# A change to a kernel

A Trainium2 kernel in raw Bass. Each change is traced through the code before it is run; then its result is given, and at the end why.

## The inputs

From the reference program:

~~~python
kernel_name = 'mk_xattn_seq_d1_seqx_r8_4beb77'
~~~

The reference program's inputs, by name, type and shape:

~~~text
x: float32 [16, 64, 128]
ctx_1024: float32 [16, 64, 128]
L0_xattn_sa_wq: float32 [128, 128]
L0_xattn_sa_bq: float32 [128]
L0_xattn_sa_wk: float32 [128, 128]
L0_xattn_sa_bk: float32 [128]
L0_xattn_sa_wv: float32 [128, 128]
L0_xattn_sa_bv: float32 [128]
L0_xattn_sa_wo: float32 [128, 128]
L0_xattn_sa_bo: float32 [128]
L0_xattn_ca_wq: float32 [128, 128]
L0_xattn_ca_bq: float32 [128]
L0_xattn_ca_wk: float32 [128, 128]
L0_xattn_ca_bk: float32 [128]
L0_xattn_ca_wv: float32 [128, 128]
L0_xattn_ca_bv: float32 [128]
L0_xattn_ca_wo: float32 [128, 128]
L0_xattn_ca_bo: float32 [128]
L0_xattn_ln1_g: float32 [128]
L0_xattn_ln1_b: float32 [128]
L0_xattn_ln2_g: float32 [128]
L0_xattn_ln2_b: float32 [128]
L0_xattn_ln3_g: float32 [128]
L0_xattn_ln3_b: float32 [128]
L0_xattn_router_w: float32 [128, 8]
L0_xattn_router_b: float32 [8]
L0_xattn_e_w1: float32 [8, 128, 512]
L0_xattn_e_b1: float32 [8, 512]
L0_xattn_e_w2: float32 [8, 512, 128]
L0_xattn_e_b2: float32 [8, 128]
~~~

## The kernel

This version passes the check below. Parts that the changes do not touch are left out, as marked.

~~~python
from contextlib import ExitStack
import concourse.bass as bass
from concourse import mybir
F32 = mybir.dt.float32
F32R = mybir.dt.float32r
BF16 = mybir.dt.bfloat16
ALU = mybir.AluOpType
ACT = mybir.ActivationFunctionType
AX = mybir.AxisListType
P = 128
D = 128
SEQ = 64
HEADS = 16
HD = D // HEADS
EPS = 1e-5
MASKED = -1e30
def build_decoder_layer(nc, x, ctx, sa, ca, ln, router_w, router_b, w1, b1, w2, b2, out):
    NSEQ = x.shape[0]
    TILES = NSEQ * SEQ // P
    UNITS = 2 * TILES
    E, _, FF = w1.shape
    FC = FF // P
    CH = 512
    CHUNKS = TILES * P // CH
    TPC = CH // P
    STEPS = CHUNKS * E
    SCALE = float(HD) ** -0.5
# ... lines 28 to 34 stand in the diff
    w1_v = w1.rearrange("e d f -> d e f")
    w2_v = w2.rearrange("e (k p) d -> p e k d", p=P)
    att = [sa, ca]
    with ExitStack() as stack:
        def sb(name, shape, dt=F32):
            return stack.enter_context(nc.sbuf_tensor(name, shape, dt))
        def ps(name, shape):
            return stack.enter_context(nc.psum_tensor(name, shape, F32))
        def sem(name):
            return stack.enter_context(nc.semaphore(name))
        scores_ps = ps("scores_ps", [P, 2, 2, 512])
        probsT_ps = ps("probsT_ps", [P, 2, 512])
        act_ps = ps("act_ps", [P, 512])
        dve_ps = ps("dve_ps", [P, 512])
        LOGITS = 256
# ... lines 50 to 54 left out
        NB1 = E * FC
        bias_rows = sb("bias_rows", [NB1 + E, D])
        bias_cols = sb("bias_cols", [P, NB1 + E])
        col = {n: sb(f"col_{n}", [D, 1]) for n in ["bq0", "bk0", "bq1", "bk1", "g0", "b0", "g1", "b1"]}
        bc = {n: sb(f"bc_{n}", [P, D]) for n in ["bv0", "bv1", "bo0", "bo1", "g0", "b0", "g2", "b2"]}
        rb_bc = sb("rb_bc", [P, E])
        rw_sb = sb("rw_sb", [D, E])
        select = sb("select", [2 * E, E, P], F32R)
        ident = sb("ident", [P, P])
# ... lines 64 to 67 left out
        rank = sb("rank", [P, E])
        w1_raw = sb("w1_raw", [D, 2, FF])
        w1_hi = sb("w1_hi", [D, E, FF], F32R)
        w1_lo = sb("w1_lo", [D, E, FF], F32R)
        y2T_hi = sb("y2T_hi", [P, TILES * P], F32R)
        y2T_lo = sb("y2T_lo", [P, TILES * P], F32R)
# ... lines 74 to 91 left out
        r_one = sb("r_one", [P, 8, TILES])
        gate = sb("gate", [P, TILES, E])
        gate_parts = sb("gate_parts", [P, TILES, 2, E], F32R)
# ... lines 95 to 102 left out
        h_hi, h_lo = (sb(n, [P, 2 * FC, CH], F32R) for n in ("h_hi", "h_lo"))
        gate_rows = sb("gate_rows", [2 * E, TILES * P], F32R)
        h_raw = probs[:].rearrange("p s (n t) -> p (s n) t", t=CH)
        acc = probsT[:, 0]
        term = probsT[:, 1].rearrange("p (n t) -> p n t", n=2)
        gate_all = yT[:, 0].rearrange("p (n t) -> p n t", n=2)[:, :, 0:CH]
        r_buf = vals[:, 0].rearrange("p t h v -> p (t h v)")[:, 0:9 * TILES * E].rearrange(
# ... lines 110 to 116 left out
        src_in = [[sem(f"src_in{a}{i}") for i in range(2)] for a in range(2)]
        w_in = {k: sem(f"w_in_{k[1]}{k[0]}") for k in wqkvo}
        col_in = {k: sem(f"col_in_{k}") for k in col if k[0:2] in ("bq", "bk")}
        bv_in = [sem(f"bv_in{a}") for a in range(2)]
        lnp_in, bo0_in, bias_in, small_in, bias_done = (
            sem("lnp_in"), sem("bo0_in"), sem("bias_in"), sem("small_in"), sem("bias_done"))
        biasT_ready = sem("biasT_ready")
        keys_in = [sem(f"keys_in{s}") for s in range(4)]
        w1_in = [sem(f"w1_in{e}") for e in range(E)]
        w2_in = [sem(f"w2_in{e}") for e in range(E)]
        zeroed, vals_zeroed = sem("zeroed"), [sem(f"vals_zeroed{a}") for a in range(2)]
        consts = sem("consts")
        pro_ready, pro_act, pro_dve = sem("pro_ready"), sem("pro_act"), sem("pro_dve")
        spread_act, spread_dve = sem("spread_act"), sem("spread_dve")
        q_ready, q_used = sem("q_ready"), sem("q_used")
        scores_ready, max_ready, shifted = sem("scores_ready"), sem("max_ready"), sem("shifted")
        probs_ready, probsT_ready, probsT_copied = sem("probs_ready"), sem("probsT_ready"), sem("probsT_copied")
        pv_ready, weighed_ready, weighedT_ready = sem("pv_ready"), sem("weighed_ready"), sem("weighedT_ready")
        rsum_ready, mixed_ready = sem("rsum_ready"), sem("mixed_ready")
        mixedT_ready, mixedT_used = sem("mixedT_ready"), sem("mixedT_used")
        proj_ready, summed_ready, stats_ready = sem("proj_ready"), sem("summed_ready"), sem("stats_ready")
        mv_ready, veps_ready, rstd_ready = sem("mv_ready"), sem("veps_ready"), sem("rstd_ready")
        xn_ready, xnT_ready, yT_ready = sem("xn_ready"), sem("xnT_ready"), sem("yT_ready")
# ... lines 140 to 147 stand in the diff
        gate_cast, select_ready, normed_ready, term_ready, accT_ready, accT_used = sem("gate_cast"), sem("select_ready"), sem("normed_ready"), sem("term_ready"), sem("accT_ready"), sem("accT_used")
        up_ready, gelu_ready, down_ready, acc_ready = sem("up_ready"), sem("gelu_ready"), sem("down_ready"), sem("acc_ready")
        l3chain, ve3_ready, rstd3_ready, y_ready, stored = (
            sem("l3chain"), sem("ve3_ready"), sem("rstd3_ready"), [sem(f"y_ready{p}") for p in range(CHUNKS + 1)], sem("stored"))
        chain_g = sem("chain_g")
# ... lines 153 to 156 left out
        OPENING = [n for n, o in enumerate(side) if o[4] is None]
        def side_bank(n):
            if side[n][4] is not None:
                return scores_ps[:, (side[n][4] + 1) % 2, 0, :]
            return scores_ps[:, n // 2, n % 2, :] if n < 4 else probsT_ps[:, n - 4, :]
# ... lines 162 to 164 left out
        def product(what, a, part):
            return next(n for n, o in enumerate(side) if o[:3] == (what, a, part))
        def side_of(rnd):
            return next((n for n, o in enumerate(side) if o[4] == rnd), None)
        B1_ROUND = TILES + 4
        ACT_HEADS = 6
        PARTS = [(c * TPC, TPC) for c in range(CHUNKS - 1)] + [(TILES - TPC, TPC // 2), (TILES - TPC // 2, TPC // 2)]
# ... lines 172 to 177 stand in the diff
            half = TILES // 2
            def column(n, v):
                return sp.dma_start(col[n][:], v.rearrange("(d a) -> d a", a=1))
            def load_w(a, n):
                sp.dma_start(wqkvo[a, n][:], att[a]["w" + n]).then_inc(w_in[a, n], 16)
            def load_src(a, i):
                dst, src = ((x_sb, x_tok), (ctx_sb, ctx_tok))[a]
                sp.dma_start(dst[:, i * half:(i + 1) * half, :], src[:, i * half:(i + 1) * half, :]).then_inc(src_in[a][i], 16)
# ... lines 186 to 199 left out
            def spread_keys(s):
# ... lines 201 to 204 left out
                if s >= 2:
                    sp.wait_ge(scores_ready, (s - 1) * TPC)
                for h in range(HEADS):
                    r = slice(h * HD, (h + 1) * HD)
# ... lines 209 to 247 left out
        def _(act):
# ... lines 249 to 260 left out
            def q_copy(u):
# ... lines 262 to 266 left out
                nc.scalar.activation(qT[:, u % 2, :], act_ps[:, 0:P], ACT.Identity,
                                     bias=col[f"bq{a}"][:]).then_inc(q_used, 1)
# ... lines 269 to 277 left out
            def mixedT_copy(t):
                u = t - 3
                if 0 <= u < UNITS:
                    act.wait_ge(mixedT_ready, u + 1)
                    if u >= 2:
                        act.wait_ge(proj_ready, u - 1)
                    nc.scalar.copy(mixedT[:, u % 2, :], act_ps[:, 0:P]).then_inc(mixedT_used, 1)
            def yT_copy(t):
                u = t - 4
                if u >= 0:
                    n, tile = u // TILES, u % TILES
                    act.wait_ge(xnT_ready, u + 1)
                    if u == 0:
                        act.wait_ge(lnp_in, 16 * 7)
                    nc.scalar.activation(yT[:, n, tile * P:(tile + 1) * P], act_ps[:, 0:P], ACT.Identity,
                                         bias=col[f"b{n}"][:], scale=col[f"g{n}"][:]).then_inc(yT_ready, 1)
            def weighed_copy(t):
                u = t - 2
                if 0 <= u < UNITS:
                    act.wait_ge(pv_ready, u + 1)
                    if u >= 2:
                        act.wait_ge(weighedT_ready, u - 1)
                    elif u == 0:
                        act.wait_ge(select_ready, 1)
                    nc.scalar.copy(weighed[:, u % 2, :], scores_ps[:, (t + 1) % 2, 1, :]).then_inc(weighed_ready, 1)
            def queries(t):
                if t + 1 < UNITS:
                    q_copy(t + 1)
                if t == B1_ROUND:
                    act.wait_ge(biasT_ready, 1)
                    nc.scalar.copy(bias_cols[:], act_ps[:, 128:128 + NB1 + E]).then_inc(bias_done, 1)
            def probsT_copy(t):
                u = t - 1
                if 0 <= u < UNITS:
                    if u >= 2:
                        act.wait_ge(pv_ready, u - 1)
                    for half in range(2):
                        act.wait_ge(probsT_ready, 2 * u + half + 1)
                        nc.scalar.copy(probsT[:, u % 2, half * 512:half * 512 + 512],
                                       probsT_ps[:, half, :]).then_inc(probsT_copied, 1)
# ... lines 318 to 320 left out
            def exponentials(t):
                if t < UNITS:
                    act.wait_ge(shifted, t + 1)
                    nc.scalar.activation(probs[:, t % 2, :], probs[:, t % 2, :], ACT.Exp,
                                         scale=SCALE).then_inc(probs_ready, 1)
            def w1_leading(t):
                e = t - 2
                if 0 <= e < E:
                    act.wait_ge(w1_in[e], 16)
                    nc.scalar.copy(w1_hi[:, e, :], w1_raw[:, e % 2, :]).then_inc(w1_hi_ready, 1)
                e = t - 3 * TPC
                if 0 <= e < E:
# ... lines 333 to 339 stand in the diff
                queries(t)
                probsT_copy(t)
# ... lines 342 to 379 stand in the diff
            src_sb = [x_sb, ctx_sb]
            def side_product(n):
                what, a, part, who, rnd = side[n]
                bank = side_bank(n)
                if what == "T":
                    pe.wait_ge(src_in[a][part], 16)
                    for j in range(4):
                        mm = nc.tensor.transpose(bank[:, j * P:(j + 1) * P], src_sb[a][:, part * 4 + j, :], ident[:])
                elif what == "K":
# ... lines 389 to 391 left out
                    mm = nc.tensor.matmul(bank, wqkvo[a, "k"][:], srcT[:, a, part * 512:part * 512 + 512],
                                          start=True, stop=True)
                else:
# ... lines 395 to 397 left out
                    for j in range(4):
                        b = part * 4 + j
                        for r in range(2):
                            mm = nc.tensor.matmul(bank[r * SEQ:(r + 1) * SEQ, j * D:(j + 1) * D],
                                                  srcT[:, a, b * SEQ:(b + 1) * SEQ], wqkvo[a, "v"][:],
                                                  start=True, stop=True)
                mm.then_inc(pro_ready, 1)
            def q_product(u):
# ... lines 406 to 412 left out
                else:
                    pe.wait_ge(yT_ready, tile + 1)
                    rhs = yT[:, 0, tile * P:(tile + 1) * P]
                nc.tensor.matmul(act_ps[:, 0:P], wqkvo[a, "q"][:], rhs, start=True, stop=True).then_inc(q_ready, 1)
# ... lines 417 to 423 left out
            def scores(t, half):
                if t >= UNITS:
                    return
                slot = t % 2
# ... lines 428 to 447 left out
                for b in range(2):
                    mm = nc.tensor.matmul(
# ... lines 450 to 454 left out
            def mixed_transpose(t):
                u, w = t - 4, t - 3
                if 0 <= w < UNITS:
                    pe.wait_ge(mixed_ready, w + 1)
                    if u - 1 >= 0:
                        pe.wait_ge(yT_ready, u)
                    nc.tensor.transpose(act_ps[:, 0:P], mixed[:, w % 2, :], ident[:]).then_inc(mixedT_ready, 1)
            def project(t):
                w = t - 3
                if 0 <= w < UNITS:
                    pe.wait_ge(mixedT_used, w + 1)
                    pe.wait_ge(w_in[w // TILES, "o"], 16)
                    nc.tensor.matmul(dve_ps[:, 0:D], mixedT[:, w % 2, :], wqkvo[w // TILES, "o"][:],
                                     start=True, stop=True).then_inc(proj_ready, 1)
            def xn_transpose(t):
                u = t - 4
                if u >= 0:
                    pe.wait_ge(xn_ready, u + 1)
                    nc.tensor.transpose(act_ps[:, 0:P], xn[:, u % 2, :], ident[:]).then_inc(xnT_ready, 1)
# ... lines 474 to 481 left out
            def weigh(t):
                v, other = t - 2, (t + 1) % 2
                if 0 <= v < UNITS:
                    a, tile = v // TILES, v % TILES
                    pe.wait_ge(probsT_copied, 2 * v + 2)
                    pe.wait_ge(pro_dve, read_count(product("V", a, tile // 2))[1])
                    pe.wait_ge(shifted, min(t, UNITS))
                    for hp in range(HP):
                        r = (hp % 2) * SEQ
                        mm = nc.tensor.matmul(
                            scores_ps[r:r + VW, other, 1, (hp // 2) * P:(hp // 2 + 1) * P],
                            vals[:, a, tile, hp, :], probsT[:, v % 2, hp * P:(hp + 1) * P], start=True, stop=True)
                    mm.then_inc(pv_ready, 1)
            def queries(t):
                u, w = t - 4, t - 3
                if t + 1 < UNITS:
                    if u >= 0:
                        pe.wait_ge(yT_ready, u + 1)
                    elif w >= 0:
                        pe.wait_ge(mixedT_used, w + 1)
                    if t == B1_ROUND:
                        pe.wait_ge(bias_in, 16 * 2)
                        nc.tensor.transpose(act_ps[:, 128:128 + NB1 + E], bias_rows[:],
                                            ident[0:NB1 + E, 0:NB1 + E]).then_inc(biasT_ready, 1)
                    q_product(t + 1)
            def probs_transpose(t):
                p = t - 1
                if 0 <= p < UNITS:
                    pe.wait_ge(probs_ready, p + 1)
                    for half in range(2):
                        if p >= 1:
                            pe.wait_ge(probsT_copied, 2 * p - 1 + half)
                        else:
                            pe.wait_ge(*read_count(OPENING[4 + half]))
                        for j in range(4):
                            hp = half * 4 + j
                            mm = nc.tensor.transpose(probsT_ps[:, half, j * P:(j + 1) * P],
                                                     probs[:, p % 2, hp * P:(hp + 1) * P], ident[:])
                        mm.then_inc(probsT_ready, 1)
            def logits(t):
                u = t - 4
                if u >= TILES:
                    tile = u % TILES
                    if u == TILES:
                        pe.wait_ge(small_in, 16 * 4)
                        pe.wait_ge(bias_done, 1)
                    pe.wait_ge(yT_ready, u + 1)
                    if t + 1 < UNITS:
# ... lines 530 to 536 stand in the diff
                if 0 <= v < UNITS:
                    pe.wait_ge(weighed_ready, v + 1)
                    if w >= 0:
                        pe.wait_ge(summed_ready, w + 1)
# ... lines 541 to 547 stand in the diff
                project(t)
                xn_transpose(t)
                side_stage(t)
# ... lines 551 to 572 stand in the diff
                if g >= 2:
                    pe.wait_ge(term_ready, g - 1)
                if g == E + 1:
                    pe.wait_ge(accT_used, 1)
                halves = 2 if g == STEPS - 1 else 1
                for half in range(halves):
                    t = slice(half * CH // 2, (half + 1) * CH // 2) if halves == 2 else slice(0, CH)
                    if half == 1:
                        pe.wait_ge(term_ready, g)
                    for k in range(FC):
                        n = g * FC + k
                        pe.wait_ge(h_lo_ready, n + 1)
                        for i, (w, h) in enumerate(((w2_hi, h_hi), (w2_lo, h_hi), (w2_hi, h_lo))):
# ... lines 586 to 596 stand in the diff
                i, n = PARTS[p]
                pe.wait_ge(acc_ready, {LATE: STEPS + 1, LATE - 1: STEPS}.get(p, (p + 1) * E))
                for j in range(n):
# ... lines 600 to 619 stand in the diff
            transpose_sum(2)
        @block.vector
        def _(dve):
            def side_read(n):
                what, a, part, who, _ = side[n]
# ... lines 625 to 632 left out
                for par in range(2):
                    r = slice(par * SEQ, (par + 1) * SEQ)
                    for b in range(2):
                        src = side_bank(n)[r, :].rearrange("p (t b h r d) -> p t b h r d", t=2, b=2, h=HP, r=2)[:, :, b, :, par, :]
                        bias = bc[f"bv{a}"][r, :].rearrange("p (h r d) -> p h r d", h=HP, r=2)[:, :, par, :]
                        bias = bias.unsqueeze(1).broadcast_to((SEQ, 2, HP, HD))
                        c = (b * 2 + par) * HD
                        ins = nc.vector.tensor_tensor(vals[r, a, part * 2:part * 2 + 2, :, c:c + HD], src, bias, ALU.add)
# ... lines 641 to 650 left out
            for h in range(ACT_HEADS, HEADS):
                nc.vector.tensor_scalar(keys_bd[:, 0, :, h, :], keysT[:, 0, 0:8, :], own_head[:, h:h + 1], None,
                                        ALU.mult).then_inc(spread_dve, 1)
            side_read(4)
            side_read(5)
            def residual(t):
                w = t - 3
                if 0 <= w < UNITS:
                    n, tile = w // TILES, w % TILES
                    dve.wait_ge(proj_ready, w + 1)
                    if w == 0:
                        dve.wait_ge(res0_ready, 1)
                    if n == 1:
                        dve.wait_ge(res_ready, tile + 1)
                    nc.vector.tensor_tensor(summed[:, w % 2, :], dve_ps[:, 0:D], res[:, n, tile, :],
                                            ALU.add).then_inc(summed_ready, 1)
                    dve.wait_ge(summed_ready, w + 1)
                    nc.vector.bn_stats(stats[:, w % 2, :], summed[:, w % 2, :]).then_inc(stats_ready, 1)
                    dve.wait_ge(stats_ready, w + 1)
                    nc.vector.bn_aggr(mv[:, w % 2, :], stats[:, w % 2, :]).then_inc(mv_ready, 1)
                    dve.wait_ge(mv_ready, w + 1)
                    nc.vector.tensor_scalar(veps[:, w % 2:w % 2 + 1], mv[:, w % 2, 1:2], EPS, None,
                                            ALU.add).then_inc(veps_ready, 1)
# ... lines 674 to 682 left out
            def shift(t):
                if t < UNITS:
# ... lines 685 to 687 left out
                    nc.vector.tensor_tensor(
                        probs[:, t % 2, :].rearrange("p (h k) -> p h k", k=SEQ),
                        scores_ps[:, t % 2].rearrange("p a (h k) -> p (a h) k", k=SEQ),
                        top[:, t % 2, :].unsqueeze(2).broadcast_to((P, HEADS, SEQ)), ALU.subtract).then_inc(shifted, 1)
            def normalise(t):
                w = t - 3
                if 0 <= w < UNITS:
                    dve.wait_ge(rstd_ready, w + 1)
                    if w >= 2:
                        dve.wait_ge(xnT_ready, w - 1)
                        dve.wait_ge(gx_ready, min(w - 1, TILES))
                    nc.vector.tensor_scalar(xn[:, w % 2, :], summed[:, w % 2, :], mv[:, w % 2, 0:1],
                                            rstd[:, w % 2:w % 2 + 1], ALU.subtract, ALU.mult).then_inc(xn_ready, 1)
            def mix(t):
                u = t - 2
                if 0 <= u < UNITS:
                    dve.wait_ge(weighedT_ready, u + 1)
                    wt = dve_ps[:].rearrange("p (h x) -> p h x", x=SEQ)
                    nc.vector.reciprocal(rsum[:, u % 2, :].rearrange("p (h r) -> p h r", r=2),
                                         wt[:, :, 4 * HD:4 * HD + 2]).then_inc(rsum_ready, 1)
                    dve.wait_ge(rsum_ready, u + 1)
                    if u >= 2:
                        dve.wait_ge(mixedT_ready, u - 1)
                    for b in range(2):
                        q = slice(b * SEQ, (b + 1) * SEQ)
                        ins = nc.vector.tensor_tensor(
                            mixed[q, u % 2, :].rearrange("p (h r d) -> p h r d", h=HP, r=2),
                            wt[q, :, b * 2 * HD:(b + 1) * 2 * HD].rearrange("p h (r d) -> p h r d", r=2),
# ... lines 716 to 722 stand in the diff
                shift(t)
                mix(t)
                if t == 1:
                    zero_vals(1)
                normalise(t)
            count = [0]
            def link(ins):
                count[0] += 1
# ... lines 731 to 780 stand in the diff
                halves = 2 if g == STEPS - 1 else 1
                if e > 0:
                    dve.wait_ge(acc_ready, g)
                for half in range(halves):
                    w = CH // halves
                    t = slice(half * w, (half + 1) * w)
                    tok = slice(c * CH + half * w, c * CH + (half + 1) * w)
                    dve.wait_ge(down_ready, g + half + 1)
                    nc.vector.scalar_tensor_tensor(term[:, g % 2, t], probsT_ps[:, (g + half) % 2, t],
                                                   bias_cols[:, NB1 + e:NB1 + e + 1], gate_all[:, g % 2, t],
                                                   ALU.add, ALU.mult).then_inc(term_ready, 1)
                    dve.wait_ge(term_ready, g + half + 1)
                    nc.vector.tensor_tensor(acc[:, tok], term[:, g % 2, t], (yT[:, 1] if e == 0 else acc)[:, tok],
                                            ALU.add).then_inc(acc_ready, 1)
# ... lines 795 to 798 left out
            def statistics(p):
# ... lines 800 to 812 left out
                nc.vector.tensor_scalar(ve3[:, i0:i0 + n], mv3[:, i0:i0 + n, 1], EPS, None, ALU.add).then_inc(ve3_ready, 1)
                return z
            def apply(p, z):
                i0, n = PARTS[p]
                s = slice(i0, i0 + n)
                dve.wait_ge(rstd3_ready, p + 1)
                for j in range(n):
                    nc.vector.tensor_scalar(normed[:, i0 + j, :], z[:, j, :], mv3[:, i0 + j, 0:1], rstd3[:, i0 + j:i0 + j + 1],
                                            ALU.subtract, ALU.mult).then_inc(normed_ready, 1)
                if p == LATE:
                    dve.wait_ge(normed_ready, i0 + n)
                    link3(nc.vector.tensor_tensor(normed[:, s], normed[:, s],
                                                  bc["g2"][:].unsqueeze(1).broadcast_to((P, n, D)), ALU.mult))
# ... lines 826 to 835 stand in the diff
                    apply(0, z0)
            add_expert(STEPS - 1)
            z1 = statistics(1)
            z2 = statistics(2)
            apply(1, z1)
            apply(2, z2)
        @block.gpsimd
        def _(pool):
            gc = [0]
            def link(ins):
                gc[0] += 1
                ins.then_inc(chain_g, 1)
                pool.wait_ge(chain_g, gc[0])
            link(nc.gpsimd.memset(own_head[:], 1.0))
            link(nc.gpsimd.affine_select(out=own_head[:], in_=own_head[:], compare_op=ALU.is_ge, fill=0.0, base=0,
# ... lines 851 to 854 left out
            link(nc.gpsimd.memset(ident[:], 0.0))
            nc.gpsimd.affine_select(out=ident[:], in_=ident[:], compare_op=ALU.not_equal, fill=1.0, base=0,
                                    pattern=[[-1, P]], channel_multiplier=1).then_inc(consts, 1)
            pool.wait_ge(consts, 2)
            nc.gpsimd.tensor_copy(ident_bf[:], ident[:]).then_inc(consts, 1)
            pool.wait_ge(consts, 3)
            link(nc.gpsimd.memset(mask_bf[:], 0.0))
# ... lines 862 to 870 left out
            pool.dma_start(bias_rows[0:NB1, :], b1.rearrange("e (k f) -> (e k) f", f=P)).then_inc(bias_in, 16)
# ... lines 872 to 963 left out
~~~

## The check

Each version is built for the chip and then run in the instruction-level simulator with its race detector on. The run must end, and the outputs must be finite and agree with the reference within bounds. A version can fail by a data race, a semaphore race, a deadlock, NaN or inf, wrong values, a read of memory that it has not written, or a refusal by the build. The simulator fills memory that was never written with NaN and refuses most reads of bytes that still belong to an earlier tile.

## Change 1, to the kernel above

~~~diff
--- before.py
+++ after.py
@@ -28,7 +28,6 @@
     HP = HEADS // 2
     SW = HEADS * SEQ
     SETW = 2 * TPC * SW
-    LAST = UNITS + 4
     x_tok = x.rearrange("(t b) s d -> (b s) t d", b=2)
     ctx_tok = ctx.rearrange("(t b) s d -> (b s) t d", b=2)
     out_tok = out.rearrange("(t b) s d -> (b s) t d", b=2)
@@ -140,8 +139,8 @@
         res0_ready, gx_ready, res_ready = sem("res0_ready"), sem("gx_ready"), sem("res_ready")
         w1_hi_ready, w1_lo_ready = sem("w1_hi_ready"), sem("w1_lo_ready")
         y2T_hi_ready, y2T_lo_ready = sem("y2T_hi_ready"), sem("y2T_lo_ready")
-        logits_ready, rchain, r_exp_in, r_exp = sem("logits_ready"), sem("rchain"), sem("r_exp_in"), sem("r_exp")
-        gate_ready, gate_parts_ready = sem("gate_ready"), sem("gate_parts_ready")
+        logits_ready, logits_used, rchain, r_exp_in, r_exp = sem("logits_ready"), sem("logits_used"), sem("rchain"), sem("r_exp_in"), sem("r_exp")
+        gate_parts_ready = sem("gate_parts_ready")
         gateT_ready, gate_rows_ready, gate_all_ready = sem("gateT_ready"), sem("gate_rows_ready"), sem("gate_all_ready")
         w2_hi_ready, w2_lo_ready, h_hi_ready, h_lo_ready = (
             sem("w2_hi_ready"), sem("w2_lo_ready"), sem("h_hi_ready"), sem("h_lo_ready"))
@@ -172,6 +171,10 @@
         LATE = len(PARTS) - 1
         def summed_bank(p):
             return probsT_ps[:, (E - 1) % 2, :] if p < LATE - 1 else scores_ps[:, 0, p - LATE + 1, :]
+        cast_bank = [dve_ps, act_ps]
+        def up_bank(n):
+            return scores_ps[:, n % 2, n % FC // 2, :]
+        EXP1_STEP, EXP2_STEP, ROWS_STEP = 2, 3, E - 2
         block = stack.enter_context(nc.Block())
         @block.sync
         def _(sp):
@@ -333,7 +336,7 @@
                     act.wait_ge(w2_in[e], 16)
                     act.wait_ge(scores_ready, 3 * TPC)
                     nc.scalar.copy(w2_hi[:, e].rearrange("p k d -> p (k d)"), w1_raw[:, e % 2, :]).then_inc(w2_hi_ready, 1)
-            for t in range(LAST):
+            for t in range(UNITS):
                 mixedT_copy(t)
                 yT_copy(t)
                 weighed_copy(t)
@@ -342,38 +345,70 @@
                 side_stage(t)
                 exponentials(t)
                 w1_leading(t)
-            act.wait_ge(r_exp_in, 1)
-            nc.scalar.activation(r_buf[:, 2], r_buf[:, 1], ACT.Exp).then_inc(r_exp, 1)
-            act.wait_ge(r_exp_in, 2)
-            nc.scalar.activation(r_one[:, 4], r_one[:, 3], ACT.Exp).then_inc(r_exp, 1)
-            def gelus(g):
-                e = g % E
-                for k in range(FC + 1):
-                    n = g * FC + k
-                    if k < FC:
-                        act.wait_ge(up_ready, n + 1)
-                        if n >= 4:
-                            act.wait_ge(h_lo_ready, n - 3)
-                        nc.scalar.activation(h_raw[:, n % 4, :], scores_ps[:, k // 2, k % 2, :],
-                                             ACT.Gelu, bias=bias_cols[:, e * FC + k:e * FC + k + 1]).then_inc(gelu_ready, 1)
-                    if k >= 1:
-                        act.wait_ge(gelu_ready, n)
-                        if g >= 2:
-                            act.wait_ge(down_ready, g - 1)
-                        nc.scalar.copy(h_hi[:, (n - 1) % (2 * FC), :], h_raw[:, (n - 1) % 4, :]).then_inc(h_hi_ready, 1)
+            def router_exp(c, i):
+                tiles = slice(c * TPC, (c + 1) * TPC)
+                act.wait_ge(r_exp_in, 2 * c + i + 1)
+                if i == 0:
+                    nc.scalar.activation(r_buf[:, 2, tiles], r_buf[:, 1, tiles], ACT.Exp).then_inc(r_exp, 1)
+                else:
+                    nc.scalar.activation(r_one[:, 4, tiles], r_one[:, 3, tiles], ACT.Exp).then_inc(r_exp, 1)
+            def leading(n):
+                act.wait_ge(gelu_ready, n + 1)
+                if n >= 2 * FC:
+                    act.wait_ge(down_ready, n // FC - 1)
+                nc.scalar.copy(h_hi[:, n % (2 * FC), :], h_raw[:, n % 4, :]).then_inc(h_hi_ready, 1)
+            def gelu(n):
+                act.wait_ge(up_ready, n + 1)
+                if n >= 4:
+                    act.wait_ge(h_lo_ready, n - 3)
+                i = n % NB1
+                nc.scalar.activation(h_raw[:, n % 4, :], up_bank(n), ACT.Gelu,
+                                     bias=bias_cols[:, i:i + 1]).then_inc(gelu_ready, 1)
+                if n >= 1:
+                    leading(n - 1)
             def gate_copy(g):
                 act.wait_ge(gate_cast, g + 1)
                 if g >= 2:
                     act.wait_ge(term_ready, g - 1)
-                nc.scalar.copy(gate_all[:, g % 2, :], (act_ps, dve_ps)[g % 2][:, :]).then_inc(gate_all_ready, 1)
-            for g in range(STEPS):
-                gelus(g)
-                if g >= 1:
-                    gate_copy(g - 1)
-                if g == 0:
-                    act.wait_ge(gateT_ready, 1)
-                    for c, bank in enumerate((act_ps, dve_ps)):
-                        nc.scalar.copy(gate_rows[:, c * CH:(c + 1) * CH], bank[0:2 * E, :]).then_inc(gate_rows_ready, 1)
+                nc.scalar.copy(gate_all[:, g % 2, :], cast_bank[g % 2][:, :]).then_inc(gate_all_ready, 1)
+            def rows_copy(c):
+                act.wait_ge(gateT_ready, c + 1)
+                nc.scalar.copy(gate_rows[:, c * CH:(c + 1) * CH], cast_bank[0][0:2 * E, :]).then_inc(gate_rows_ready, 1)
+            mixedT_copy(UNITS)
+            yT_copy(UNITS)
+            router_exp(0, 0)
+            probsT_copy(UNITS)
+            weighed_copy(UNITS)
+            w1_leading(UNITS)
+            router_exp(0, 1)
+            gelu(0)
+            mixedT_copy(UNITS + 1)
+            gelu(1)
+            yT_copy(UNITS + 1)
+            weighed_copy(UNITS + 1)
+            w1_leading(UNITS + 1)
+            gelu(2)
+            gelu(3)
+            mixedT_copy(UNITS + 2)
+            yT_copy(UNITS + 2)
+            rows_copy(0)
+            gelu(4)
+            w1_leading(UNITS + 2)
+            gelu(5)
+            gelu(6)
+            gelu(7)
+            gate_copy(0)
+            yT_copy(UNITS + 3)
+            w1_leading(UNITS + 3)
+            for g in range(2, STEPS):
+                for n in range(g * FC, (g + 1) * FC):
+                    gelu(n)
+                gate_copy(g - 1)
+                if g in (EXP1_STEP, EXP2_STEP):
+                    router_exp(1, int(g == EXP2_STEP))
+                if g == ROWS_STEP:
+                    rows_copy(1)
+            leading(STEPS * FC - 1)
             gate_copy(STEPS - 1)
         @block.tensor
         def _(pe):
@@ -530,7 +565,7 @@
                         pe.wait_ge(q_used, t + 2)
                     mm = nc.tensor.matmul(act_ps[:, LOGITS + tile * E:LOGITS + (tile + 1) * E],
                                           yT[:, 1, tile * P:(tile + 1) * P], rw_sb[:], start=True, stop=True)
-                    if tile == TILES - 1:
+                    if tile % TPC == TPC - 1:
                         mm.then_inc(logits_ready, 1)
             def weighed_transpose(t):
                 v, w = t - 2, t - 3
@@ -541,7 +576,7 @@
                     for r in range(4):
                         mm = nc.tensor.transpose(dve_ps[:, r * P:(r + 1) * P], weighed[:, v % 2, r * P:(r + 1) * P], ident[:])
                     mm.then_inc(weighedT_ready, 1)
-            for t in range(LAST):
+            for t in range(UNITS):
                 scores(t, 0)
                 mixed_transpose(t)
                 scores(t, 1)
@@ -551,22 +586,23 @@
                 weigh(t)
                 queries(t)
                 probs_transpose(t)
+                weighed_transpose(t)
                 logits(t)
-                weighed_transpose(t)
-            def up(g):
-                c, e = g // E, g % E
+            def up(n):
+                c, e, k = n // FC // E, n // FC % E, n % FC
                 pe.wait_ge(w1_lo_ready, e + 1)
                 pe.wait_ge(y2T_lo_ready, (c + 1) * TPC)
-                for k in range(FC):
-                    n = g * FC + k
-                    if g >= 1:
-                        pe.wait_ge(gelu_ready, n - FC + 1)
-                    o = scores_ps[:, k // 2, k % 2, :]
-                    f = slice(k * P, (k + 1) * P)
-                    tok = slice(c * CH, (c + 1) * CH)
-                    nc.tensor.matmul(o, w1_hi[:, e, f], y2T_hi[:, tok], start=True, stop=False)
-                    nc.tensor.matmul(o, w1_hi[:, e, f], y2T_lo[:, tok], start=False, stop=False)
-                    nc.tensor.matmul(o, w1_lo[:, e, f], y2T_hi[:, tok], start=False, stop=True).then_inc(up_ready, 1)
+                if n < 2:
+                    pe.wait_ge(shifted, UNITS - 1 + n)
+                elif n < 4:
+                    pe.wait_ge(weighed_ready, UNITS + 2 - n)
+                else:
+                    pe.wait_ge(gelu_ready, n - FC + 1)
+                f = slice(k * P, (k + 1) * P)
+                tok = slice(c * CH, (c + 1) * CH)
+                nc.tensor.matmul(up_bank(n), w1_hi[:, e, f], y2T_hi[:, tok], start=True, stop=False)
+                nc.tensor.matmul(up_bank(n), w1_hi[:, e, f], y2T_lo[:, tok], start=False, stop=False)
+                nc.tensor.matmul(up_bank(n), w1_lo[:, e, f], y2T_hi[:, tok], start=False, stop=True).then_inc(up_ready, 1)
             def down(g):
                 e = g % E
                 pe.wait_ge(w2_lo_ready, e + 1)
@@ -586,11 +622,16 @@
                             mm = nc.tensor.matmul(probsT_ps[:, (g + half) % 2, t], w[:, e, k, :], h[:, n % (2 * FC), t],
                                                   start=(k == 0 and i == 0), stop=(k == FC - 1 and i == 2))
                     mm.then_inc(down_ready, 1)
-            cast_bank = [act_ps, dve_ps]
             def cast_gate(g):
                 c, e = g // E, g % E
+                if g == 0:
+                    pe.wait_ge(select_ready, 1)
+                if g == 1:
+                    pe.wait_ge(yT_ready, UNITS)
+                    pe.wait_ge(logits_used, CHUNKS)
                 if g >= 2:
                     pe.wait_ge(gate_all_ready, g - 1)
+                pe.wait_ge(gate_rows_ready, 1 if g < ROWS_STEP else CHUNKS)
                 nc.tensor.matmul(cast_bank[g % 2][:, :], select[:, e, :], gate_rows[:, c * CH:(c + 1) * CH],
                                  start=True, stop=True).then_inc(gate_cast, 1)
             def transpose_sum(p):
@@ -600,20 +641,55 @@
                     mm = nc.tensor.transpose(summed_bank(p)[:, j * P:(j + 1) * P],
                                              acc[:, (i + j) * P:(i + j + 1) * P], ident[:])
                 mm.then_inc(accT_ready, 1)
+            def gate_transpose(c):
+                pe.wait_ge(gate_parts_ready, 2 * (c + 1))
+                if c == 0:
+                    pe.wait_ge(summed_ready, UNITS)
+                else:
+                    pe.wait_ge(gate_all_ready, ROWS_STEP - 1)
+                for j in range(TPC):
+                    mm = nc.tensor.transpose(cast_bank[0][0:2 * E, j * P:(j + 1) * P],
+                                             gate_parts[:, c * TPC + j].bitcast(F32).rearrange("p n e -> p (n e)"), ident[:])
+                mm.then_inc(gateT_ready, 1)
+            pe.wait_ge(logits_used, 1)
+            mixed_transpose(UNITS)
             up(0)
-            pe.wait_ge(gate_parts_ready, 2)
-            for i in range(TILES):
-                mm = nc.tensor.transpose(cast_bank[i // TPC][0:2 * E, (i % TPC) * P:(i % TPC + 1) * P],
-                                         gate_parts[:, i].bitcast(F32).rearrange("p n e -> p (n e)"), ident[:])
-            mm.then_inc(gateT_ready, 1)
+            project(UNITS)
+            xn_transpose(UNITS)
+            probs_transpose(UNITS)
+            weigh(UNITS)
+            up(1)
+            logits(UNITS)
+            weighed_transpose(UNITS)
+            mixed_transpose(UNITS + 1)
+            project(UNITS + 1)
+            xn_transpose(UNITS + 1)
+            weigh(UNITS + 1)
+            logits(UNITS + 1)
+            weighed_transpose(UNITS + 1)
+            up(2)
+            up(3)
+            mixed_transpose(UNITS + 2)
+            up(4)
+            project(UNITS + 2)
+            xn_transpose(UNITS + 2)
+            up(5)
+            logits(UNITS + 2)
+            gate_transpose(0)
+            up(6)
+            up(7)
+            cast_gate(0)
+            xn_transpose(UNITS + 3)
+            logits(UNITS + 3)
             for g in range(1, STEPS + 1):
-                if g < STEPS:
-                    up(g)
-                if g == 1:
-                    pe.wait_ge(gate_rows_ready, CHUNKS)
-                    pe.wait_ge(select_ready, 1)
-                cast_gate(g - 1)
+                if 2 <= g < STEPS:
+                    for n in range(g * FC, (g + 1) * FC):
+                        up(n)
+                if g >= 2:
+                    cast_gate(g - 1)
                 down(g - 1)
+                if g == ROWS_STEP:
+                    gate_transpose(1)
                 if g == E + 1:
                     transpose_sum(0)
             transpose_sum(1)
@@ -716,7 +792,7 @@
                             rsum[q, u % 2, :].rearrange("p (h r) -> p h r", r=2).unsqueeze(3).broadcast_to((SEQ, HP, 2, HD)),
                             ALU.mult)
                     ins.then_inc(mixed_ready, 1)
-            for t in range(LAST):
+            for t in range(UNITS):
                 maximum(t)
                 residual(t)
                 side_stage(t)
@@ -731,50 +807,59 @@
                 ins.then_inc(rchain, 1)
                 dve.wait_ge(rchain, count[0])
             def over_experts(v):
-                return v.unsqueeze(2).broadcast_to((P, TILES, E))
-            lg, sh, ex, pr, key, pick1, left, pick2, tmp = (r_buf[:, i] for i in range(9))
-            lmax, lsum, m1, dif, e21, den, gate1, gate2 = (r_one[:, i] for i in range(8))
-            ranks = rank[:].unsqueeze(1).broadcast_to((P, TILES, E))
-            dve.wait_ge(logits_ready, 1)
-            dve.wait_ge(small_in, 16 * 4)
-            link(nc.vector.tensor_tensor(lg, act_ps[:, LOGITS:LOGITS + TILES * E].rearrange("p (t e) -> p t e", e=E),
-                                         rb_bc[:].unsqueeze(1).broadcast_to((P, TILES, E)), ALU.add))
-            link(nc.vector.tensor_reduce(lmax, lg, AX.X, ALU.max))
-            nc.vector.tensor_tensor(sh, lg, over_experts(lmax), ALU.subtract).then_inc(r_exp_in, 1)
-            dve.wait_ge(r_exp, 1)
-            link(nc.vector.tensor_reduce(lsum, ex, AX.X, ALU.add))
-            link(nc.vector.reciprocal(den, lsum))
-            link(nc.vector.tensor_tensor(pr, ex, over_experts(den), ALU.mult))
-            link(nc.vector.tensor_reduce(m1, pr, AX.X, ALU.max))
-            def pick(src, most, chosen):
-                link(nc.vector.tensor_tensor(key, src, over_experts(most), ALU.is_equal))
-                link(nc.vector.tensor_tensor(key, key, ranks, ALU.mult))
-                link(nc.vector.tensor_reduce(lmax, key, AX.X, ALU.max))
-                link(nc.vector.tensor_tensor(chosen, key, over_experts(lmax), ALU.is_equal))
-            pick(pr, m1, pick1)
-            link(nc.vector.scalar_tensor_tensor(left.rearrange("p t e -> p (t e)"), pick1.rearrange("p t e -> p (t e)"),
-                                                -2.0, pr.rearrange("p t e -> p (t e)"), ALU.mult, ALU.add))
-            link(nc.vector.tensor_reduce(lsum, left, AX.X, ALU.max))
-            nc.vector.tensor_tensor(dif, lsum, m1, ALU.subtract).then_inc(r_exp_in, 1)
-            pick(left, lsum, pick2)
-            dve.wait_ge(r_exp, 2)
-            link(nc.vector.tensor_scalar(den, e21, 1.0, None, ALU.add))
-            link(nc.vector.reciprocal(gate1, den))
-            link(nc.vector.tensor_tensor(gate2, gate1, e21, ALU.mult))
-            link(nc.vector.tensor_tensor(pick1, pick1, over_experts(gate1), ALU.mult))
-            link(nc.vector.tensor_tensor(tmp, pick2, over_experts(gate2), ALU.mult))
-            nc.vector.tensor_tensor(gate[:], pick1, tmp, ALU.add).then_inc(gate_ready, 1)
-            dve.wait_ge(gate_ready, 1)
-            nc.vector.tensor_copy(gate_parts[:, :, 0, :], gate[:]).then_inc(gate_parts_ready, 1)
-            dve.wait_ge(gate_parts_ready, 1)
-            nc.vector.tensor_tensor(gate_parts[:, :, 1, :], gate[:], gate_parts[:, :, 0, :].bitcast(F32),
-                                    ALU.subtract).then_inc(gate_parts_ready, 1)
-            def remainders(g):
-                for n in range(g * FC, (g + 1) * FC):
-                    dve.wait_ge(h_hi_ready, n + 1)
-                    slot = n % (2 * FC)
-                    nc.vector.tensor_tensor(h_lo[:, slot, :], h_raw[:, n % 4, :], h_hi[:, slot, :].bitcast(F32),
-                                            ALU.subtract).then_inc(h_lo_ready, 1)
+                return v.unsqueeze(2).broadcast_to((P, TPC, E))
+            def router_views(c):
+                t = slice(c * TPC, (c + 1) * TPC)
+                return [r_buf[:, i, t] for i in range(9)] + [r_one[:, i, t] for i in range(8)]
+            ranks = rank[:].unsqueeze(1).broadcast_to((P, TPC, E))
+            def router_logits(c):
+                lg, sh, ex, pr, key, pick1, left, pick2, tmp, lmax, lsum, m1, dif, e21, den, gate1, gate2 = router_views(c)
+                dve.wait_ge(logits_ready, c + 1)
+                dve.wait_ge(small_in, 16 * 4)
+                first = LOGITS + c * TPC * E
+                nc.vector.tensor_tensor(lg, act_ps[:, first:first + TPC * E].rearrange("p (t e) -> p t e", e=E),
+                                        rb_bc[:].unsqueeze(1).broadcast_to((P, TPC, E)), ALU.add).then_inc(logits_used, 1)
+                dve.wait_ge(logits_used, c + 1)
+                link(nc.vector.tensor_reduce(lmax, lg, AX.X, ALU.max))
+                nc.vector.tensor_tensor(sh, lg, over_experts(lmax), ALU.subtract).then_inc(r_exp_in, 1)
+            def router_picks(c):
+                lg, sh, ex, pr, key, pick1, left, pick2, tmp, lmax, lsum, m1, dif, e21, den, gate1, gate2 = router_views(c)
+                dve.wait_ge(r_exp, 2 * c + 1)
+                link(nc.vector.tensor_reduce(lsum, ex, AX.X, ALU.add))
+                link(nc.vector.reciprocal(den, lsum))
+                link(nc.vector.tensor_tensor(pr, ex, over_experts(den), ALU.mult))
+                link(nc.vector.tensor_reduce(m1, pr, AX.X, ALU.max))
+                def pick(src, most, chosen):
+                    link(nc.vector.tensor_tensor(key, src, over_experts(most), ALU.is_equal))
+                    link(nc.vector.tensor_tensor(key, key, ranks, ALU.mult))
+                    link(nc.vector.tensor_reduce(lmax, key, AX.X, ALU.max))
+                    link(nc.vector.tensor_tensor(chosen, key, over_experts(lmax), ALU.is_equal))
+                def flat(v):
+                    return v.rearrange("p t e -> p (t e)")
+                pick(pr, m1, pick1)
+                link(nc.vector.scalar_tensor_tensor(flat(left), flat(pick1), -2.0, flat(pr), ALU.mult, ALU.add))
+                link(nc.vector.tensor_reduce(lsum, left, AX.X, ALU.max))
+                nc.vector.tensor_tensor(dif, lsum, m1, ALU.subtract).then_inc(r_exp_in, 1)
+                pick(left, lsum, pick2)
+            def router_gates(c):
+                lg, sh, ex, pr, key, pick1, left, pick2, tmp, lmax, lsum, m1, dif, e21, den, gate1, gate2 = router_views(c)
+                t = slice(c * TPC, (c + 1) * TPC)
+                dve.wait_ge(r_exp, 2 * c + 2)
+                link(nc.vector.tensor_scalar(den, e21, 1.0, None, ALU.add))
+                link(nc.vector.reciprocal(gate1, den))
+                link(nc.vector.tensor_tensor(gate2, gate1, e21, ALU.mult))
+                link(nc.vector.tensor_tensor(pick1, pick1, over_experts(gate1), ALU.mult))
+                link(nc.vector.tensor_tensor(tmp, pick2, over_experts(gate2), ALU.mult))
+                link(nc.vector.tensor_tensor(gate[:, t], pick1, tmp, ALU.add))
+                nc.vector.tensor_copy(gate_parts[:, t, 0, :], gate[:, t]).then_inc(gate_parts_ready, 1)
+                dve.wait_ge(gate_parts_ready, 2 * c + 1)
+                nc.vector.tensor_tensor(gate_parts[:, t, 1, :], gate[:, t], gate_parts[:, t, 0, :].bitcast(F32),
+                                        ALU.subtract).then_inc(gate_parts_ready, 1)
+            def remainder(n):
+                dve.wait_ge(h_hi_ready, n + 1)
+                slot = n % (2 * FC)
+                nc.vector.tensor_tensor(h_lo[:, slot, :], h_raw[:, n % 4, :], h_hi[:, slot, :].bitcast(F32),
+                                        ALU.subtract).then_inc(h_lo_ready, 1)
             def add_expert(g):
                 c, e = g // E, g % E
                 dve.wait_ge(gate_all_ready, g + 1)
@@ -826,10 +911,36 @@
                     dve.wait_ge(l3chain, l3[0])
                     nc.vector.tensor_tensor(y3[:, s, :], normed[:, s],
                                             bc["b2"][:].unsqueeze(1).broadcast_to((P, n, D)), ALU.add).then_inc(y_ready[p], 1)
-            for g in range(STEPS):
-                remainders(g)
-                if g >= 1:
-                    add_expert(g - 1)
+            router_logits(0)
+            residual(UNITS)
+            router_picks(0)
+            normalise(UNITS)
+            mix(UNITS)
+            router_gates(0)
+            residual(UNITS + 1)
+            normalise(UNITS + 1)
+            mix(UNITS + 1)
+            remainder(0)
+            remainder(1)
+            residual(UNITS + 2)
+            remainder(2)
+            normalise(UNITS + 2)
+            remainder(3)
+            remainder(4)
+            remainder(5)
+            remainder(6)
+            remainder(7)
+            for g in range(1, STEPS):
+                if g >= 2:
+                    for n in range(g * FC, (g + 1) * FC):
+                        remainder(n)
+                add_expert(g - 1)
+                if g == 1:
+                    router_logits(1)
+                if g == EXP1_STEP:
+                    router_picks(1)
+                if g == EXP2_STEP:
+                    router_gates(1)
                 if g == E + 1:
                     z0 = statistics(0)
                 if g == E + 2:
~~~

### Trace

1. The hunks in order.
- `LAST` goes.
- Semaphore `logits_used` comes, `gate_ready` goes: the count is unchanged.
- `cast_bank = [dve_ps, act_ps]` (order swapped), `up_bank(n)` = `scores_ps[:, n % 2, n % FC // 2]`, and three step constants.
- ACT: the round loop ends at `UNITS`; the four tail rounds are unrolled among router exponentials, gelus, `rows_copy` and `gate_copy`.
- PE: `logits_ready` counts once per chunk; `weighed_transpose` precedes `logits`; `up` takes one n; `cast_gate` has new waits; `gate_transpose(c)` goes through `dve_ps`; the tail is unrolled.
- DVE: the router is split per chunk, `remainders` becomes `remainder(n)`, and the tail is unrolled.

2. Sizes. The old two-bank `enumerate` gives CHUNKS=2, so TILES=8, UNITS=16 and TPC=4. The old `k // 2, k % 2` gives FC=4. `w1_leading` with e=t-12 and t up to 19 gives E=8, so STEPS=16, ROWS_STEP=6 and NB1=32. `i = n % NB1` equals the old `e*FC+k`.

3. Is a tail call lost?
- ACT: `mixedT_copy` (u=t-3) needs 16..18, `yT_copy` 16..19, `weighed_copy` 16..17, `probsT_copy` 16, `w1_leading` 16..19; all appear.
- PE: `mixed_transpose` and `project` 16..18, `xn_transpose` and `logits` 16..19, `weigh` and `weighed_transpose` 16..17, `probs_transpose` 16; all appear.
- DVE: `residual` and `normalise` 16..18, `mix` 16..17; all appear.
- `side_stage` past round 15 would serve no attention unit. Its body is left out, as are most Pool lines, which might name `LAST` or `gate_ready`; the printed text does not settle that.

4. Does `router_logits(0)` collide in `act_ps`? It waits `logits_ready` 1, given by `logits(15)` (tile 3), which waited `yT_ready` 12, so ACT's `yT_copy(15)` read is over and no q copy remains. PE next meets `pe.wait_ge(logits_used, 1)` before `mixed_transpose(16)`. The PSUM page of the Trainium skill makes any two engines on one bank and quadrant an error, even two reads; here DVE is alone in the bank.
That wait forms no cycle: DVE finishes round 15 on `weighedT_ready` 14, which PE issued before it.

5. `scores_ps` and the early ups.
- `up(0)`, bank (0,0): `shifted` 15 means unit 14's slot 0 was read.
- `up(1)`, (1,0): `shifted` 16.
- `up(2)`, (0,1): `weigh(17)` writes `other`=0, and `weighed_ready` 16 closes its read.
- `up(3)`, (1,1): `weigh(16)`, closed by `weighed_ready` 15.
- `up(4)`: `gelu_ready` 1, same bank as n=0.
- `weigh(17)` into (0,1) follows `weighed_transpose(15)`, which waited `weighed_ready` 14.
- `transpose_sum(1)` and `(2)` reuse (0,0) and (0,1), after `acc_ready` 16 and 17, past the last gelu.

6. `dve_ps` in the tail, in PE order.
- `project(16)` needs `mixedT_used` 14, hence `mix(15)` has read.
- `weighed_transpose(16)` needs `summed_ready` 14.
- `project(17)` follows `mixed_ready` 15; `weighed_transpose(17)` needs `summed_ready` 15; `project(18)` follows `mixed_ready` 16.
- `gate_transpose(0)` waits `summed_ready` 16, the last residual.
- `cast_gate(0)` waits `gate_rows_ready` 1, after `rows_copy(0)` read the bank.

Each rewrite has its reader closed.

7. `act_ps` in the tail. `xn_transpose(16)` follows `project(16)`'s `mixedT_used` 14; `mixed_transpose(17)` waits `yT_ready` 13; `logits(17)` waits `yT_ready` 14; and so to `logits(19)` on `yT_ready` 16. Chunk 1 logits sit at columns 288..319, outside the 0..127 rewrites. `router_logits(1)` then reads alone, and `cast_gate(1)`, which overwrites the bank, waits `pe.wait_ge(logits_used, CHUNKS)`.

8. Aliases.
- `h_raw` slots 0,1 are `probs` slot 0 and slots 2,3 are slot 1. ACT passes `probsT_copy(16)`, waiting `probsT_ready` 32, before `gelu(0)`, so all transposes of `probs` are complete.
- `acc` and `term` lie in `probsT`, written after `down_ready` 1, and matmuls complete in program order after `weigh(17)`.
- `r_buf` lies in `vals[:, 0]`, last read by `weigh(9)`.
- `gate_all` is `yT[:, 0]`, whose last `q_product` was in round 14; `gate_copy(0)` waits on a later PE matmul.
- `down(0)` writes `probsT_ps` bank 0 after `h_lo_ready` 1, itself behind `probsT_copy(16)`.

9. Cycle hunt, first part. DVE `router_picks(0)` needs `r_exp` 1. ACT reaches it after `yT_copy(16)`, needing `xn_transpose(16)` with `xn_ready` 13 from `normalise(15)`: no loop. `router_gates(0)` needs `r_exp` 2, placed before `gelu(0)`. `residual(17)`, behind it, feeds `weighed_transpose(17)`. ACT `rows_copy(0)` stands before `gelu(4)` and needs `gate_transpose(0)`, which needs `residual(18)`, behind `remainder(1)`, which needs `h_hi_ready` 2 from `leading(1)` inside `gelu(2)`. That is earlier on ACT. `up(4)` and `up(5)`, ahead on PE, need only `gelu_ready` 1 and 2. Closed.

10. Second part. `remainder(7)` needs `leading(7)`, which sits in `gelu(8)`. That needs `up(8)`, after `logits(19)` and `down(0)` on PE. `logits(19)` needs `yT_copy(19)`, after `gelu(7)` (`h_lo_ready` 4) and `gate_copy(0)`. `xn_transpose(19)` needs `normalise(18)`, which precedes `remainder(3)`. `down(0)` needs `h_lo_ready` 4 only. `gelu(8)` needs `h_lo_ready` 5. Then `add_expert(0)`, `router_logits(1)`, `cast_gate(1)`, `gate_copy(1)` run in turn. No loop.

11. Middle trips. ACT at g=2 waits `r_exp_in` 3, from `router_logits(1)` at DVE g=1. At g=3 it waits 4, from `router_picks(1)` after `add_expert(1)`, whose preceding `remainder(11)` needs only `gelu(12)`, already past. `router_gates(1)` at DVE g=3 brings `gate_parts_ready` 4; its `remainder(15)` needs `gelu(16)` at ACT g=4. At PE g=6, `gate_transpose(1)` waits `gate_all_ready` 5, so `gate_copy(4)` has left `dve_ps`; `cast_gate(6)` waits `gate_rows_ready` 2, after `rows_copy(1)`. ACT's `rows_copy(1)` follows `gate_copy(5)`, and `down(5)` needs `h_lo_ready` 24, from `leading(23)` in `gelu(24)`. Closed. The last `leading(63)` stands after the loop, so `remainder(63)` is served.

12. Router arithmetic. The seventeen views match nine `r_buf` and eight `r_one` planes; index 3 is `dif`, 4 is `e21`, as `router_exp` uses. Every DVE read-after-write is linked or waits on `logits_used`, `r_exp` or `gate_parts_ready` 2c+1. `bias_cols` reaches `gelu(0)` through `bias_done`, which PE awaited in `logits(12)`.

13. What remains: `up(0)` now waits `y2T_lo_ready` 4 ahead of `project(16)`. If Pool makes tile 3's remainder only after `rstd` of unit 13, a cycle would follow. Those Pool lines are left out. Tile 3's input is ready at `yT_ready` 12, before that unit.

14. No printed line opens a fault. The riskiest new access is `cast_gate(1)` over unread chunk-1 logits in `act_ps`, closed by `pe.wait_ge(logits_used, CHUNKS)`. The remaining doubt is a deadlock through Pool's unseen order. A pass is forecast.

Verdict before the run: it passes the check (chance of passing: 80 in 100).

### Result

The version passed the check.

## Why change 1 passed

A near version failed with a data race:

~~~text
PsumBankConflict: PSUM bank conflict (core 0): Activation READ(dve_ps) and the earlier PE WRITE(dve_ps) both use PSUM bank 7, partitions 0-31, and nothing orders them: the earlier instruction is PE instruction #740 and engine Activation is only synchronized with PE instructions through #727.
Prior Instruction I-2235 :  PE Matmult wait:S[gate_rows_ready]>=1 out=[dt.float32@dve_ps_set:[[512, 128], [1, 512]]] in=[dt.float32r@gate_rows_set:[[1024, 16], [1, 512]], dt.float32r@select_set+768:[[1024, 16], [1, 128]]] start_tensor_calc=True stop_tensor_calc=True tile_size=(32, 128) tile_position=(0, 0)  update:S[gate_cast]++1
[cut]
~~~

From that version to this one:

~~~diff
--- before.py
+++ after.py
@@ -632,5 +632,5 @@
                 if g >= 2:
                     pe.wait_ge(gate_all_ready, g - 1)
-                pe.wait_ge(gate_rows_ready, c + 1)
+                pe.wait_ge(gate_rows_ready, 1 if g < ROWS_STEP else CHUNKS)
                 nc.tensor.matmul(cast_bank[g % 2][:, :], select[:, e, :], gate_rows[:, c * CH:(c + 1) * CH],
                                  start=True, stop=True).then_inc(gate_cast, 1)
~~~

The place most easily broken is bank `dve_ps`, which is `cast_bank[0]`, at step 6. PE issues `gate_transpose(1)` at the end of its trip g=6 and `cast_gate(6)` in the next trip, into the same bank. Between them ACT must read the transposes in `rows_copy(1)`, after `gate_copy(5)`. The line `pe.wait_ge(gate_rows_ready, 1 if g < ROWS_STEP else CHUNKS)` makes `cast_gate(6)` wait for 2, which only `rows_copy(1)` brings. Its other wait, `gate_all_ready` 5, ends with `gate_copy(4)`, which comes earlier on ACT. `cast_gate(5)` must not wait for 2, since `gate_copy(5)` precedes `rows_copy(1)`; the value 1 below ROWS_STEP avoids that cycle.

The near version waited `c + 1`, which is 1 for g=6. Its message shows that wait, `S[gate_rows_ready]>=1`, on a PE Matmult into `dve_ps` with `select_set+768`; 768 is 6 times 128, so e=6. The message does not print the ACT read, but it can only be `rows_copy(1)`: `gate_copy(4)` is closed by `gate_all_ready` 5, `gate_copy(5)` reads `act_ps`, and `gate_copy(6)` waits on `gate_cast`. The rule is in the message and in the Trainium skill's PSUM page: two engines on one bank and quadrant must be ordered.

On a chip. No chip run of this version is shown, and a pass in the simulator leaves that open.

The trace in hindsight. The forecast was right. Step 11 decided it: "`cast_gate(6)` waits `gate_rows_ready` 2, after `rows_copy(1)`", exactly the wait the near version lacked.

Step 9 is false in "need only `gelu_ready` 1 and 2": `up(4)` and `up(5)` also wait `w1_lo_ready` 2 and `y2T_lo_ready` 4. Step 10 is false in "`down(0)` needs `h_lo_ready` 4 only": it also waits `w2_lo_ready` 1. None of these extra waits closes a cycle, as the run ended. Step 11 skips a link: `h_lo_ready` 24 comes from `remainder(23)` on DVE, which `leading(23)` only feeds through `h_hi_ready` 24.

Step 3 on `side_stage` and the unseen names, and step 13 on Pool's order, rested on left-out lines. The pass settles for the simulator that neither stops this version.

To carry over. When two chunks pass through one PSUM bank that a later step also overwrites, check that the overwriting step's wait counts the copy scheduled just before it, not the chunk whose data it uses.
